# A change to a kernel

A Trainium2 kernel in raw Bass. Each change is traced through the code before it is run; then its result is given, and at the end why.

## The inputs

From the reference program:

~~~python
kernel_name = 'mk_macaron_d1_jaxref_r4_16d556'
_drawn_inputs = setup_inputs
def setup_inputs(seed: int=0):
    np.random.seed(seed)
    _w = jnp.asarray
    def _L0_attn_setup():
        import jax, jax.numpy as jnp
        import numpy as np
        import math
        B, T, D, H = (2, 512, 256, 16)
        DH = D // H
        def rotate_half(x):
            x1 = x[..., ::2]
            x2 = x[..., 1::2]
            return jnp.stack((-x2, x1), axis=-1).reshape(x.shape)
        key = jax.random.key(seed)
        k1, k2, k3 = jax.random.split(key, 3)
        x = jax.random.normal(k1, (B, T, D), dtype=jnp.float32)
        Wqkv = jax.random.normal(k2, (3 * D, D), dtype=jnp.float32) * (1.0 / math.sqrt(D))
        Wo = jax.random.normal(k3, (D, D), dtype=jnp.float32) * (1.0 / math.sqrt(D))
        return {'x': x, 'Wqkv': Wqkv, 'Wo': Wo}
    _L0_attn_in = _L0_attn_setup()
    def _L0_ffn_setup():
        import jax, jax.numpy as jnp
        import numpy as np
        TOP_K = 2
        key = jax.random.key(seed)
        ks = jax.random.split(key, 6)
        B, S, D, E = (8, 1024, 256, 8)
        s = 1.0 / np.sqrt(D)
        return {'x': jax.random.normal(ks[0], (B, S, D), dtype=jnp.float32), 'Wr': jax.random.normal(ks[1], (D, E), dtype=jnp.float32) * s, 'br': jnp.zeros((E,), dtype=jnp.float32), 'W1': jax.random.normal(ks[2], (E, D, D), dtype=jnp.float32) * s, 'b1': jnp.zeros((E, D), dtype=jnp.float32), 'W2': jax.random.normal(ks[3], (E, D, D), dtype=jnp.float32) * s, 'b2': jnp.zeros((E, D), dtype=jnp.float32)}
    _L0_ffn_in = _L0_ffn_setup()
    _d = {'L0_attn_x': _L0_attn_in['x'], 'L0_attn_Wqkv': _L0_attn_in['Wqkv'], 'L0_attn_Wo': _L0_attn_in['Wo'], 'L0_ffn_Wr': _L0_ffn_in['Wr'], 'L0_ffn_br': _L0_ffn_in['br'], 'L0_ffn_W1': _L0_ffn_in['W1'], 'L0_ffn_b1': _L0_ffn_in['b1'], 'L0_ffn_W2': _L0_ffn_in['W2'], 'L0_ffn_b2': _L0_ffn_in['b2']}
    _x0 = _d['L0_attn_x']
    _d['L0_attn_x'] = jax.random.normal(jax.random.fold_in(jax.random.key(seed), 1), (32, 512, 256), dtype=_x0.dtype)
    del _x0
    return _d
def setup_inputs(seed=0):
    import zlib
    import numpy as np
    out = dict(_drawn_inputs(seed))
    spreads = {'L0_ffn_br': (0.0, 0.1), 'L0_ffn_b1': (0.0, 0.1), 'L0_ffn_b2': (0.0, 0.1)}
    factors = {}
    for name, (base, spread) in spreads.items():
        noise = np.random.default_rng([zlib.crc32(name.encode()), seed]).standard_normal(out[name].shape)
        drawn = base * np.exp(spread * noise) if base else spread * noise
        out[name] = jnp.asarray(drawn.astype(out[name].dtype))
    for name, factor in factors.items():
        out[name] = (out[name] * factor).astype(out[name].dtype)
    return out
~~~

## The kernel

This version passes the check below. Parts that the changes do not touch are left out, as marked.

~~~python
from contextlib import ExitStack
import concourse.bass as bass
from concourse import mybir
ALU = mybir.AluOpType
ACT = mybir.ActivationFunctionType
AX_X = mybir.AxisListType.X
F32 = mybir.dt.float32
F16 = mybir.dt.float16
BF16 = mybir.dt.bfloat16
I32 = mybir.dt.int32
U32 = mybir.dt.uint32
P = 128
B, T, D = 32, 512, 256
E, TOP_K = 8, 2
NT = T // P
NC = D // P
EPS = 1e-5
H = 16
DH = D // H
GH = 4
MX_BANK = (0, 1, 0, 1, 2, 0, 1, 2, 0, 1, 2)
TURN_BANK = 2
HALF = 0.5
class At:
    def __init__(self, k, c):
        self.k, self.c = k, c
    def __add__(self, n):
        return At(self.k, self.c + n)
    @property
    def par(self):
        return self.c % 2
    @property
    def half(self):
        return self.k + self.c // 2
    @property
    def b(self):
        return self.k * 2 + self.c
def wait(eng, sem, value):
    if isinstance(value, int) and value <= 0:
        return
    eng.wait_ge(sem, value)
def hold(sp, issue, sem, value):
    if isinstance(value, int) and value <= 0:
        return
    sp.wait_ge(sem, value)
    sp.sem_inc(issue, 1)
class Tables:
    pass
class Split:
    def __init__(self, hi, lo):
        self.hi, self.lo = hi, lo
TERMS = (("hi", "hi"), ("lo", "hi"), ("hi", "lo"))
def over_samples(eng, step):
    step(At(0, 0), first=True, last=False)
    step(At(0, 1), first=False, last=False)
    with eng.Fori(0, (B - 4) // 2) as k:
        step(At(k, 2), first=False, last=False)
        step(At(k, 3), first=False, last=False)
    step(At(0, B - 2), first=False, last=False)
    step(At(0, B - 1), first=False, last=True)
def layernorm_stats(nc, dve, stats_step, stats_done, b, x, stats, pair, ve):
    for t in range(NT):
        ins = nc.vector.bn_stats(stats[:, t, :], x[:, t, :])
    ins.then_inc(stats_step, 1)
    dve.wait_ge(stats_step, 3 * b + 1)
    nc.vector.tensor_tensor(pair[:, 0, :], stats[:, :, 1], stats[:, :, 4], ALU.add)
    nc.vector.tensor_tensor(pair[:, 1, :], stats[:, :, 1], stats[:, :, 4], ALU.subtract)
    nc.vector.tensor_tensor(pair[:, 2, :], stats[:, :, 2], stats[:, :, 5], ALU.add).then_inc(stats_step, 1)
    dve.wait_ge(stats_step, 3 * b + 2)
    nc.vector.tensor_scalar(ve[:, 1, :], pair[:, 0, :], -0.5, None, ALU.mult)
    nc.vector.tensor_tensor(pair[:, 3, :], pair[:, 1, :], pair[:, 1, :], ALU.mult)
    nc.vector.tensor_scalar(pair[:, 4, :], pair[:, 2, :], 1.0 / D, EPS, ALU.mult, ALU.add).then_inc(stats_step, 1)
    dve.wait_ge(stats_step, 3 * b + 3)
    nc.vector.scalar_tensor_tensor(out=ve[:, 0, :], in0=pair[:, 3, :], scalar=0.25, in1=pair[:, 4, :],
                                   op0=ALU.mult, op1=ALU.add).then_inc(stats_done, 1)
def build_tables(nc, tab, W1, W2, b1T, WqkvT, WoT):
    with ExitStack() as ctx:
        sb = lambda n, s, d: ctx.enter_context(nc.sbuf_tensor(n, s, d))
        sem = lambda n: ctx.enter_context(nc.semaphore(n))
# ... lines 80 to 88 left out
        def _(sp):
            sp.dma_start(w1f[:].rearrange("p e (c n) -> p e c n", c=NC),
                         W1.rearrange("e (c p) n -> p e c n", p=P)).then_inc(loaded["w1"], 16)
            sp.dma_start(w2f[:].rearrange("p e (c n) -> p e c n", c=NC),
                         W2.rearrange("e (c p) n -> p e c n", p=P)).then_inc(loaded["w2"], 16)
            sp.dma_start(tab.b1[:], b1T).then_inc(loaded["b1"], 16)
            sp.wait_ge(loaded["b1"], 16)
        @block.scalar
        def _(act):
            act.dma_start(qkvf[:], WqkvT.rearrange("(c p) n -> p c n", p=P)).then_inc(loaded["qkv"], 16)
            act.dma_start(wof[:], WoT.rearrange("(c p) n -> p c n", p=P)).then_inc(loaded["wo"], 16)
            act.wait_ge(loaded["w1"], 16)
            nc.scalar.activation(tab.w1.hi[:], w1f[:], ACT.Copy).then_inc(w1_hi, 1)
            act.wait_ge(loaded["qkv"], 16)
            nc.scalar.activation(tab.qkv.hi[:], qkvf[:], ACT.Copy).then_inc(small_hi, 1)
            act.wait_ge(loaded["wo"], 16)
            nc.scalar.activation(tab.wo.hi[:], wof[:], ACT.Copy).then_inc(small_hi, 1)
        @block.vector
        def _(dve):
            dve.wait_ge(loaded["w2"], 16)
            nc.vector.tensor_copy(tab.w2.hi[:], w2f[:]).then_inc(w2_hi, 1)
            dve.wait_ge(w1_hi, 1)
            nc.vector.tensor_tensor(tab.w1.lo[:], w1f[:], tab.w1.hi[:], ALU.subtract).then_inc(tables_done, 1)
            dve.wait_ge(w2_hi, 1)
            nc.vector.tensor_tensor(tab.w2.lo[:], w2f[:], tab.w2.hi[:], ALU.subtract).then_inc(tables_done, 1)
            dve.wait_ge(small_hi, 2)
            nc.vector.tensor_tensor(tab.qkv.lo[:], qkvf[:], tab.qkv.hi[:], ALU.subtract).then_inc(tables_done, 1)
            nc.vector.tensor_tensor(tab.wo.lo[:], wof[:], tab.wo.hi[:], ALU.subtract).then_inc(tables_done, 1)
            dve.wait_ge(tables_done, 8)
        @block.gpsimd
        def _(pool):
            nc.gpsimd.memset(tab.ident[:], 0.0).then_inc(ident_zeroed, 1)
            nc.gpsimd.memset(tab.minus_half[:], -0.5).then_inc(tables_done, 1)
            nc.gpsimd.memset(tab.quarter[:], HALF / TOP_K).then_inc(tables_done, 1)
            nc.gpsimd.memset(tab.identb[:], 0.0).then_inc(ident_zeroed, 1)
            nc.gpsimd.memset(tab.mask[:], 0.0).then_inc(ident_zeroed, 1)
            pool.wait_ge(ident_zeroed, 3)
            nc.gpsimd.affine_select(out=tab.ident[:], in_=tab.ident[:], compare_op=ALU.not_equal, fill=1.0,
                                    base=0, pattern=[[-1, P]], channel_multiplier=1).then_inc(tables_done, 1)
            nc.gpsimd.affine_select(out=tab.identb[:], in_=tab.identb[:], compare_op=ALU.not_equal, fill=1.0,
                                    base=0, pattern=[[-1, P]], channel_multiplier=1).then_inc(ident_zeroed, 1)
            nc.gpsimd.affine_select(out=tab.mask[:], in_=tab.mask[:], compare_op=ALU.is_ge, fill=-1e30,
                                    base=0, pattern=[[-1, P]], channel_multiplier=1).then_inc(tables_done, 1)
            pool.wait_ge(ident_zeroed, 4)
def ffn_phase(nc, tag, tab, src, dst, Wr, br, b2):
    with ExitStack() as ctx:
        sb = lambda n, s, d: ctx.enter_context(nc.sbuf_tensor(f"{tag}_{n}", s, d))
        pb = lambda n, s, d: ctx.enter_context(nc.psum_tensor(f"{tag}_{n}", s, d))
        sem = lambda n: ctx.enter_context(nc.semaphore(f"{tag}_{n}"))
# ... lines 138 to 185 left out
        def load_x(sp, s):
            hold(sp, issue, xn_done, NT * s.b - NT)
            hold(sp, issue, res_ready, s.b - 1)
            sp.dma_start(x[s.par][:].rearrange("p t d -> p (t d)"),
                         src_v[bass.ds(s.b, 1)].rearrange("b p n -> p (b n)")).then_inc(x_loaded[s.par], 16)
        def route(sp, s, k):
            return sp.value_load(routes[0:1, bass.ds(s.b * TOP_K + k, 1)], min_val=0, max_val=E - 1)
        @block.sync
        def _(sp):
            sp.dma_start(row[:], src[:, 0, :]).then_inc(row_loaded, 16)
            sp.dma_start(wr[:], Wr.rearrange("(c p) e -> p c e", p=P)).then_inc(wr_loaded, 16)
            sp.dma_start(brb[:], br.rearrange("(a e) -> a e", a=1).broadcast_to([B, E])).then_inc(wr_loaded, 16)
            load_x(sp, At(0, 0))
            load_x(sp, At(0, 1))
            sp.wait_ge(r_top, 2)
            sp.dma_start(routes[:].rearrange("a (b k) -> a b k", k=TOP_K), top_i[:, 0:TOP_K]).then_inc(routes_loaded, 16)
            sp.wait_ge(routes_loaded, 16)
            def load_first(s):
                e = [route(sp, s, k) for k in range(TOP_K)]
                hold(sp, issue, h_done, 4 * s.b - 4)
                hold(sp, issue, gelu_done, 8 * s.b - 8)
                for k in range(TOP_K):
                    sp.dma_start(w1[s.par].hi[:, k, :], tab.w1.hi[:, bass.ds(e[k], 1), :]).then_inc(w1_loaded[s.par], 16)
                    sp.dma_start(w1[s.par].lo[:, k, :], tab.w1.lo[:, bass.ds(e[k], 1), :]).then_inc(w1_loaded[s.par], 16)
                    sp.dma_start(b1s[s.par][:, k, :], tab.b1[:, bass.ds(e[k], 1), :]).then_inc(w1_loaded[s.par], 16)
                hold(sp, issue, res_ready, s.b - 1)
                for k in range(TOP_K):
                    sp.dma_start(b2s[s.par][:, k, :], b2[bass.ds(e[k], 1), :].broadcast_to([P, D])).then_inc(b2_loaded[s.par], 16)
                return e
            def load_second(s, e):
                hold(sp, issue, y_done, 2 * s.b - 2)
                for k in range(TOP_K):
                    sp.dma_start(w2[s.par].hi[:, k, :], tab.w2.hi[:, bass.ds(e[k], 1), :]).then_inc(w2_loaded[s.par], 16)
                    sp.dma_start(w2[s.par].lo[:, k, :], tab.w2.lo[:, bass.ds(e[k], 1), :]).then_inc(w2_loaded[s.par], 16)
            load_second(At(0, 0), load_first(At(0, 0)))
            def step(s, last_x):
                e = load_first(s + 1)
                if not last_x:
                    load_x(sp, s + 2)
                load_second(s + 1, e)
                if not (isinstance(s.b, int) and s.b == 0):
                    store(s + -1)
            def store(s):
                hold(sp, issue, out_done, 2 * s.b + 2)
                sp.dma_start(dst_v[bass.ds(s.b, 1)].rearrange("b p n -> p (b n)"),
                             res[s.par][:].rearrange("p t d -> p (t d)")).then_inc(stored[s.par], 16)
            step(At(0, 0), False)
            step(At(0, 1), False)
            with sp.Fori(0, (B - 4) // 2) as k:
                step(At(k, 2), False)
                step(At(k, 3), False)
            step(At(0, B - 2), True)
            store(At(0, B - 2))
            store(At(0, B - 1))
            for i in range(2):
                hold(sp, issue, stored[i], 16 * (B // 2))
        @block.gpsimd
        def _(pool):
            pool.wait_ge(r_stats, 4)
            nc.gpsimd.tensor_tensor(row_rstd[:], row_ve[:, 0:1], tab.minus_half[0:B, 0:1], ALU.pow).then_inc(r_rstd, 1)
            pool.wait_ge(r_rstd, 1)
            nc.gpsimd.tensor_scalar(row_n[:], row[:], row_ve[:, 1:2], row_rstd[:, 0:1], ALU.add, ALU.mult).then_inc(r_norm, 1)
            def norm(s):
                pool.wait_ge(stats_done, s.b + 1)
                nc.gpsimd.tensor_tensor(rstd[:], ve[:, 0, :], tab.minus_half[:, 0:NT], ALU.pow).then_inc(rstd_done, 1)
                wait(pool, xT_done, NC * s.b)
                pool.wait_ge(rstd_done, s.b + 1)
                pool.sem_inc(norm_starts, 1)
                for t in range(NT):
                    nc.gpsimd.tensor_scalar(xn[:, t, :], x[s.par][:, t, :], ve[:, 1, t:t + 1], rstd[:, t:t + 1],
                                            ALU.add, ALU.mult).then_inc(xn_done, 1)
            def residual(s):
                pool.wait_ge(b2_loaded[s.par], 16 * TOP_K * (s.half + 1))
                pool.wait_ge(x_loaded[s.par], 16 * (s.half + 1))
                wait(pool, stored[s.par], 16 * s.half)
                nc.gpsimd.tensor_tensor(b2sum[:], b2s[s.par][:, 0, :], b2s[s.par][:, 1, :], ALU.add).then_inc(b2_step, 1)
                pool.wait_ge(b2_step, 2 * s.b + 1)
                nc.gpsimd.tensor_tensor(b2q[:], b2sum[:], tab.quarter[:], ALU.mult).then_inc(b2_step, 1)
                pool.wait_ge(b2_step, 2 * s.b + 2)
                nc.gpsimd.tensor_tensor(res[s.par][:], x[s.par][:],
                                        b2q[:].rearrange("p (t d) -> p t d", t=1).broadcast_to([P, NT, D]),
                                        ALU.add).then_inc(res_ready, 1)
            norm(At(0, 0))
            def step(s, first, last):
                if not last:
                    norm(s + 1)
                residual(s)
            over_samples(pool, step)
        @block.vector
        def _(dve):
            dve.wait_ge(row_loaded, 16)
            nc.vector.bn_stats(row_stats[:], row[:]).then_inc(r_stats, 1)
            dve.wait_ge(r_stats, 1)
            nc.vector.bn_aggr(row_mv[:], row_stats[:]).then_inc(r_stats, 1)
            dve.wait_ge(r_stats, 2)
            nc.vector.tensor_scalar(row_ve[:, 0:1], row_mv[:, 1:2], EPS, None, ALU.add).then_inc(r_stats, 1)
            nc.vector.tensor_scalar(row_ve[:, 1:2], row_mv[:, 0:1], -1.0, None, ALU.mult).then_inc(r_stats, 1)
            dve.wait_ge(r_T, 1)
            nc.vector.tensor_copy(rowT[:].rearrange("p c b -> p (c b)"), xT_ps[0][:, 0:NC * B]).then_inc(r_Tcopied, 1)
            dve.wait_ge(r_logits, 1)
            dve.wait_ge(wr_loaded, 32)
            nc.vector.tensor_tensor(logits[:], xT_ps[1][0:B, 0:E], brb[:], ALU.add).then_inc(r_Tcopied, 1)
            dve.wait_ge(r_Tcopied, 2)
            nc.vector.max(top[:], logits[:]).then_inc(r_top, 1)
            dve.wait_ge(r_top, 1)
            nc.vector.max_index(top_i[:], top[:], logits[:]).then_inc(r_top, 1)
            def norm_stats(s):
                dve.wait_ge(x_loaded[s.par], 16 * (s.half + 1))
                wait(dve, xn_done, NT * s.b)
                layernorm_stats(nc, dve, stats_step, stats_done, s.b, x[s.par], stats, pair, ve)
            def xT_low(s):
                for c in range(NC):
                    dve.wait_ge(xT_hi, NC * s.b + c + 1)
                    nc.vector.tensor_tensor(xT[s.par].lo[:, c, :], xT_ps[c][:], xT[s.par].hi[:, c, :],
                                            ALU.subtract).then_inc(xT_lo, 1)
            norm_stats(At(0, 0))
            xT_low(At(0, 0))
            norm_stats(At(0, 1))
            def step(s, first, last):
                for j in range(4):
                    dve.wait_ge(gelu_done, 8 * s.b + 2 * j + 2)
                    wait(dve, y_done, 2 * s.b - 2)
                    nc.vector.tensor_tensor(h[s.par].lo[:, j, :], h32[j][:], h[s.par].hi[:, j, :],
                                            ALU.subtract).then_inc(h_lo, 1)
                if not last:
                    xT_low(s + 1)
                if not first:
                    output(s + -1)
                if not (isinstance(s.b, int) and s.b + 2 >= B):
                    norm_stats(s + 2)
            def output(s):
                dve.wait_ge(res_ready, s.b + 1)
                for g in range(2):
                    dve.wait_ge(y_done, 2 * s.b + g + 1)
                    r = res[s.par][:, 2 * g:2 * g + 2, :]
                    nc.vector.scalar_tensor_tensor(out=r, in0=y_ps[g][:], scalar=HALF / TOP_K, in1=r,
                                                   op0=ALU.mult, op1=ALU.add).then_inc(out_done, 1)
            over_samples(dve, step)
            output(At(0, B - 1))
        @block.scalar
        def _(act):
            def xT_high(s):
                for c in range(NC):
                    act.wait_ge(xT_done, NC * s.b + c + 1)
                    wait(act, h_done, 4 * s.b - 4)
                    nc.scalar.activation(xT[s.par].hi[:, c, :], xT_ps[c][:], ACT.Copy).then_inc(xT_hi, 1)
            xT_high(At(0, 0))
            def step(s, first, last):
                act.wait_ge(w1_loaded[s.par], 96 * (s.half + 1))
                wait(act, y_done, 2 * s.b - 2)
                for j in range(4):
                    act.wait_ge(h_done, 4 * s.b + j + 1)
                    wait(act, h_lo, 4 * s.b + j - 3)
                    bias = b1s[s.par][:, j // 2, j % 2:j % 2 + 1]
                    nc.scalar.activation(h32[j][:], h_ps[j][:], ACT.Gelu, bias=bias).then_inc(gelu_done, 1)
                    nc.scalar.activation(h[s.par].hi[:, j, :], h_ps[j][:], ACT.Gelu, bias=bias).then_inc(gelu_done, 1)
                if not last:
                    xT_high(s + 1)
            over_samples(act, step)
        @block.tensor
        def _(pe):
            pe.wait_ge(r_norm, 1)
            for c in range(NC):
                ins = nc.tensor.transpose(xT_ps[0][:, c * B:(c + 1) * B], row_n[:, c * P:(c + 1) * P], tab.ident[0:B, 0:B])
            ins.then_inc(r_T, 1)
            pe.wait_ge(r_Tcopied, 1)
            pe.wait_ge(wr_loaded, 32)
            for c in range(NC):
                ins = nc.tensor.matmul(xT_ps[1][0:B, 0:E], rowT[:, c, :], wr[:, c, :], start=(c == 0), stop=(c == NC - 1))
            ins.then_inc(r_logits, 1)
            pe.wait_ge(r_Tcopied, 2)
            def transposes(s):
                pe.wait_ge(xn_done, NT * (s.b + 1))
                wait(pe, xT_lo, NC * s.b)
                for c in range(NC):
                    for t in range(NT):
                        ins = nc.tensor.transpose(xT_ps[c][:, t * P:(t + 1) * P], xn[:, t, c * P:(c + 1) * P], tab.ident[:])
                    ins.then_inc(xT_done, 1)
            def times_w1(s):
                pe.wait_ge(xT_lo, NC * (s.b + 1))
                pe.wait_ge(w1_loaded[s.par], 96 * (s.half + 1))
                for j in range(4):
                    wait(pe, gelu_done, 8 * s.b + 2 * j - 6)
                    n = 0
                    for c in range(NC):
                        for wp, xp in TERMS:
                            w = (w1[s.par].hi if wp == "hi" else w1[s.par].lo)[:, j // 2, c * D + (j % 2) * P:c * D + (j % 2) * P + P]
                            v = (xT[s.par].hi if xp == "hi" else xT[s.par].lo)[:, c, :]
                            ins = nc.tensor.matmul(h_ps[j][:], w, v, start=(n == 0), stop=(n == 3 * NC - 1))
                            n += 1
                    ins.then_inc(h_done, 1)
            def times_w2(s):
                pe.wait_ge(w2_loaded[s.par], 64 * (s.half + 1))
                pe.wait_ge(h_lo, 4 * (s.b + 1))
                for t in range(NT):
                    if t % 2 == 0:
                        wait(pe, out_done, 2 * s.b + t // 2 - 1)
                    n = 0
                    for j in range(4):
                        for hp, wp in TERMS:
                            v = (h[s.par].hi if hp == "hi" else h[s.par].lo)[:, j, t * P:(t + 1) * P]
                            w = (w2[s.par].hi if wp == "hi" else w2[s.par].lo)[:, j // 2, (j % 2) * D:(j % 2) * D + D]
                            ins = nc.tensor.matmul(y_ps[t // 2][:, t % 2, :], v, w, start=(n == 0), stop=(n == 11))
                            n += 1
                    if t % 2:
                        ins.then_inc(y_done, 1)
            transposes(At(0, 0))
            def step(s, first, last):
                times_w1(s)
                if not last:
                    transposes(s + 1)
                if not first:
                    times_w2(s + -1)
            over_samples(pe, step)
            times_w2(At(0, B - 1))
def attention_phase(nc, tab, src, dst, cos, sin):
    with ExitStack() as ctx:
        sb = lambda n, s, d: ctx.enter_context(nc.sbuf_tensor(f"at_{n}", s, d))
        pb = lambda n, s, d: ctx.enter_context(nc.psum_tensor(f"at_{n}", s, d))
        sem = lambda n: ctx.enter_context(nc.semaphore(f"at_{n}"))
        cos_t, sin_t = sb("cos", [P, T], F32), sb("sin", [P, T], F32)
        zeros = sb("zeros", [H // 2, T], F16)
        ones = sb("ones", [H // 2, T], F16)
        x = sb("x", [P, NT, D], F32)
        xn = sb("xn", [P, NT, D], F32)
# ... lines 411 to 419 left out
        qk = Split(sb("qk_hi", [P, 4, T], F16), sb("qk_lo", [P, 4, T], F16))
        q_stack = [sb(f"q_stack{i}", [P, H, T], F16) for i in range(2)]
        k_stack = [sb(f"k_stack{i}", [P, H // 2, T], F16) for i in range(2)]
        v = [sb(f"v{i}", [P, NT, H, 2 * DH], F32) for i in range(2)]
        mx = [sb(f"mx{i}", [P, GH, NT], F32) for i in range(2)]
# ... lines 425 to 428 left out
        on = [sb(f"on{i}", [P, NT, D], F32) for i in range(2)]
        oT = Split(sb("oT_hi", [P, NC, T], F16), sb("oT_lo", [P, NC, T], F16))
        res = [sb(f"res{i}", [P, NT, D], F32) for i in range(2)]
        st_ps = [pb(f"st_ps{i}", [P, T], F32) for i in range(2)]
        mx_ps = [pb(f"mx_ps{i}", [P, T], F32) for i in range(3)]
        pv_ps = pb("pv_ps", [P, T], F32)
        x_ps = [pb(f"x_ps{i}", [P, T], F32) for i in range(2)]
        image = nc.dram_tensor("qk_image", (4, D, T), F16, kind="Internal").ap()
        tables_loaded, stacks_zeroed, stacks_set, consts_set = sem("tables_loaded"), sem("stacks_zeroed"), sem("stacks_set"), sem("consts_set")
        x_loaded, q_written, k_written, q_stacked = sem("x_loaded"), sem("q_written"), sem("k_written"), sem("q_stacked")
        k_stacked, stats_step, stats_done, rstd_done = sem("k_stacked"), sem("stats_step"), sem("stats_done"), sem("rstd_done")
        xn_starts, xn_done, xT_done, xT_hi = sem("xn_starts"), sem("xn_done"), sem("xT_done"), sem("xT_hi")
        xT_lo, qk_done, rope_in, sin_done = sem("xT_lo"), sem("qk_done"), sem("rope_in"), sem("sin_done")
        rope_done, qk_hi, qk_lo, v_done = sem("rope_done"), sem("qk_hi"), sem("qk_lo"), sem("v_done")
        v_copied, mx_done, max_done, mt_done = sem("v_copied"), sem("mx_done"), sem("max_done"), sem("mt_done")
        mt_copied, st_done, exp_done, masked = sem("mt_copied"), sem("st_done"), sem("exp_done"), sem("masked")
        pv_done, o_copied, o_turned, inverse_done = sem("pv_done"), sem("o_copied"), sem("o_turned"), sem("inverse_done")
        on_done, oT_done, oT_hi, oT_lo = sem("on_done"), sem("oT_done"), sem("oT_hi"), sem("oT_lo")
        o_done, res_done, issue, mask_starts = sem("o_done"), sem("res_done"), sem("issue"), sem("mask_starts")
        res_loaded = [sem(f"res_loaded{i}") for i in range(2)]
        stored = [sem(f"stored{i}") for i in range(2)]
        rows_set = [sem(f"rows_set{i}") for i in range(2)]
        block = ctx.enter_context(nc.Block())
        src_v = src.rearrange("b (t p) d -> b p t d", p=P)
        dst_v = dst.rearrange("b (t p) d -> b p t d", p=P)
        def schedule(eng, slot):
            for g in (2, 3):
                slot(At(0, -2), g)
            for c in range(-1, 3):
                for g in range(4):
                    slot(At(0, c), g)
            with eng.Fori(0, (B - 6) // 2) as k:
                for c in (3, 4):
                    for g in range(4):
                        slot(At(k, c), g)
            for c in range(B - 3, B + 1):
                for g in range(4):
                    slot(At(0, c), g)
            slot(At(0, B + 1), 0)
        def group(G):
            return not isinstance(G, int) or 0 <= G < B * 4
        def sample(s):
            return not isinstance(s.b, int) or 0 <= s.b < B
        def of_group(s, g, lag):
            return s + (g - lag) // 4, (g - lag) % 4
        @block.sync
        def _(sp):
            sp.dma_start(cos_t[:], cos).then_inc(tables_loaded, 16)
            sp.dma_start(sin_t[:], sin).then_inc(tables_loaded, 16)
            sp.wait_ge(stacks_zeroed, 6)
            for i in range(2):
                for par in range(2):
                    sp.dma_start(k_stack[i][64 * par + 48:64 * par + 49, :, :], ones[:]).then_inc(stacks_set, 16)
            sp.wait_ge(stacks_set, 64)
            def read_stack(stack, heads, part, rows):
                for par in range(2):
                    for at, lo in enumerate(rows):
                        img = image[2 * part + lo].rearrange("(j a r) n -> a r j n", a=2, r=DH)[par]
                        sp.dma_start(stack[64 * par + DH * at:64 * par + DH * at + DH, heads(par), :], img).then_inc(
                            k_stacked if part else q_stacked, 16)
            def slot(s, g):
                G = 4 * s.b + g
                if group(G - 1):
                    ps, pg = of_group(s, g, 1)
                    hold(sp, issue, mt_copied, G)
                    for a in range(GH):
                        row = q_stack[ps.par][64 * (a % 2) + 48:64 * (a % 2) + 49, GH * pg + a, :]
                        sp.dma_start(row.rearrange("p (i n) -> p i n", i=NT), mneg[(g - 1) % 2][NT * a:NT * (a + 1), :]).then_inc(rows_set[(g - 1) % 2], 16)
                if g == 0 and sample(s + -2):
                    n = s + -2
                    hold(sp, issue, res_done, 2 * n.b + 2)
                    sp.dma_start(dst_v[bass.ds(n.b, 1)].rearrange("b p t d -> p (b t) d"),
                                 res[n.par][:]).then_inc(stored[n.par], 16)
                if g == 0 and sample(s + -1):
                    n = s + -1
                    hold(sp, issue, stored[n.par], 16 * n.half)
                    sp.dma_start(res[n.par][:],
                                 src_v[bass.ds(n.b, 1)].rearrange("b p t d -> p (b t) d")).then_inc(res_loaded[n.par], 16)
                if g == (1 if not isinstance(s.b, int) or s.b > -2 else 2) and sample(s + 2):
                    n = s + 2
                    hold(sp, issue, xn_done, NT * n.b)
                    sp.dma_start(x[:], src_v[bass.ds(n.b, 1)].rearrange("b p t d -> p (b t) d")).then_inc(x_loaded, 16)
                if g == 1 and sample(s + 1):
                    n = s + 1
                    hold(sp, issue, qk_lo, 4 * n.b + 2)
                    for part, t in ((0, qk.hi), (1, qk.lo)):
                        sp.dma_start(image[part].rearrange("(c p) n -> p c n", p=P), t[:, 0:2, :]).then_inc(q_written, 16)
                if g == 2 and sample(s + 1):
                    n = s + 1
                    hold(sp, issue, st_done, 40 * (n.b - 1))
                    hold(sp, issue, q_written, 32 * (n.b + 1))
                    read_stack(q_stack[n.par], lambda par: slice(par, H, 2), 0, (0, 0, 1))
                    for par in range(2):
                        sp.dma_start(q_stack[n.par][64 * par + 48:64 * par + 49, par::2, :], zeros[:]).then_inc(q_stacked, 16)
                    hold(sp, issue, qk_lo, 4 * n.b + 4)
                    for part, t in ((2, qk.hi), (3, qk.lo)):
                        sp.dma_start(image[part].rearrange("(c p) n -> p c n", p=P), t[:, 2:4, :]).then_inc(k_written, 16)
                if g == 3 and sample(s + 1):
                    n = s + 1
                    hold(sp, issue, k_written, 32 * (n.b + 1))
                    read_stack(k_stack[n.par], lambda par: slice(0, H // 2), 1, (0, 1, 0))
                    hold(sp, issue, k_stacked, 96 * (n.b + 1))
                    hold(sp, issue, q_stacked, 128 * (n.b + 1))
            schedule(sp, slot)
            for i in range(2):
                hold(sp, issue, stored[i], 16 * (B // 2))
        @block.gpsimd
        def _(pool):
            for i in range(2):
                nc.gpsimd.memset(q_stack[i][:], 0.0).then_inc(stacks_zeroed, 1)
                nc.gpsimd.memset(k_stack[i][:], 0.0).then_inc(stacks_zeroed, 1)
            nc.gpsimd.memset(ones[:], 1.0).then_inc(stacks_zeroed, 1)
            nc.gpsimd.memset(zeros[:], 0.0).then_inc(stacks_zeroed, 1)
            def mask(G, at, ap, dims):
                pool.sem_inc(mask_starts, 1)
                nc.gpsimd.affine_select(out=ap, in_=ap, compare_op=ALU.is_ge, fill=0.0, base=0,
                                        pattern=[[0, d] for d in dims] + [[1, P]], channel_multiplier=-1).then_inc(masked, 1)
            def rope(n, t):
                idx = 4 * n.b + t
                pool.wait_ge(rope_in, idx + 1)
                nc.gpsimd.tensor_tensor(by_sin[t % 2][:], swapped[t % 2][:], sin_t[:], ALU.mult).then_inc(sin_done, 1)
                wait(pool, qk_lo, idx - 1)
                pool.wait_ge(sin_done, idx + 1)
                nc.gpsimd.tensor_tensor(rotated[t % 2][:], by_cos[t % 2][:], by_sin[t % 2][:], ALU.add).then_inc(rope_done, 1)
            pool.wait_ge(tables_loaded, 32)
            def slot(s, g):
                G = 4 * s.b + g
                if group(G - 2):
                    pool.wait_ge(exp_done, 10 * (G - 2) + 4)
                    mask(G, 0, probs[:, 0:4, 0:P], (4,))
                if g < 2 and sample(s + 1):
                    rope(s + 1, 2 * g)
                if g == 2 and sample(s + 2):
                    n = s + 2
                    pool.wait_ge(stats_done, n.b + 1)
                    nc.gpsimd.tensor_tensor(rstd[:], ve[:, 0, :], tab.minus_half[:, 0:NT], ALU.pow).then_inc(rstd_done, 1)
                    wait(pool, xT_done, NC * n.b)
                    pool.wait_ge(rstd_done, n.b + 1)
                    pool.sem_inc(xn_starts, 1)
                    for t in range(NT):
                        nc.gpsimd.tensor_scalar(xn[:, t, :], x[:, t, :], ve[:, 1, t:t + 1], rstd[:, t:t + 1],
                                                ALU.add, ALU.mult).then_inc(xn_done, 1)
                if group(G - 2):
                    pool.wait_ge(exp_done, 10 * (G - 2) + 8)
                    mask(G, 1, probs[:, 4:8, 0:P], (4,))
                    mask(G, 2, probs[:, 4:8, 3 * P:4 * P], (4,))
                    pool.wait_ge(exp_done, 10 * (G - 2) + 10)
                    mask(G, 3, probs[:, 8:10, :].rearrange("p c (a n) -> p (c a) n", a=2)[:, :, 0:P], (4,))
                if g < 2 and sample(s + 1):
                    rope(s + 1, 2 * g + 1)
            schedule(pool, slot)
        @block.vector
        def _(dve):
            for i in range(2):
                nc.vector.memset(v[i][:], 1.0).then_inc(consts_set, 1)
            def begin_rope(n, t):
                idx = 4 * n.b + t
                dve.wait_ge(qk_done, idx + 1)
                wait(dve, rope_done, idx - 1)
                nc.vector.tensor_tensor(by_cos[t % 2][:], x_ps[t % 2][:], cos_t[:], ALU.mult)
                nc.vector.stream_shuffle(swapped[t % 2][:], x_ps[t % 2][:], [i ^ 1 for i in range(32)]).then_inc(rope_in, 1)
            def rope_low(n, t):
                dve.wait_ge(qk_hi, 4 * n.b + t + 1)
                wait(dve, q_written if t < 2 else k_written, 32 * n.b)
                nc.vector.tensor_tensor(qk.lo[:, t, :], rotated[t % 2][:], qk.hi[:, t, :], ALU.subtract).then_inc(qk_lo, 1)
            def maxima(s, g, n):
                G = 4 * s.b + g
                dve.wait_ge(mx_done, 11 * G + n + 1)
                if n == 0:
                    wait(dve, mt_done, G - 1)
                bank = mx_ps[MX_BANK[n]]
                out = mx[g % 2]
                if n < 4:
                    o_ap, i_ap = out[:, n, 3:4], bank[:]
                elif n < 8:
                    o_ap, i_ap = out[:, n - 4, 2:3], bank[:, 0:3 * P]
                elif n < 10:
                    a = 2 * (n - 8)
                    o_ap, i_ap = out[:, a:a + 2, 1], bank[:].rearrange("p (a n) -> p a n", a=2)
                else:
                    o_ap, i_ap = out[:, :, 0], bank[:].rearrange("p (a n) -> p a n", a=4)
                nc.vector.tensor_reduce(o_ap, i_ap, AX_X, ALU.max).then_inc(max_done, 1)
            dve.wait_ge(tables_loaded, 32)
            dve.wait_ge(consts_set, 2)
            def normalise_output(s, g):
                G = 4 * s.b + g
                os, og = of_group(s, g, 3)
                turned = pv_ps[:].rearrange("p (i a d) -> p i a d", i=NT, a=GH)
                dve.wait_ge(o_turned, G - 2)
                nc.vector.reciprocal(inverse[:].rearrange("p (i a) -> p i a", i=NT), turned[:, :, :, DH]).then_inc(inverse_done, 1)
                wait(dve, oT_done, NC * (os.b - 1))
                dve.wait_ge(inverse_done, G - 2)
                for i in range(NT):
                    ins = nc.vector.tensor_tensor(
                        on[os.par][:, i, GH * DH * og:GH * DH * (og + 1)].rearrange("p (a d) -> p a d", a=GH),
                        turned[:, i, :, 0:DH],
                        inverse[:, GH * i:GH * i + GH].rearrange("p (a d) -> p a d", d=1).broadcast_to([P, GH, DH]), ALU.mult)
                ins.then_inc(on_done, 1)
            def low_of(lo, hi, n, c, hi_done, lo_done):
                dve.wait_ge(hi_done, NC * n.b + c + 1)
                nc.vector.tensor_tensor(lo[:, c, :], x_ps[c][:], hi[:, c, :], ALU.subtract).then_inc(lo_done, 1)
            def slot(s, g):
                G = 4 * s.b + g
                for n in range(11):
                    if group(G):
                        maxima(s, g, n)
                    if g in (1, 2) and sample(s + 1) and n in (0, 3):
                        rope_low(s + 1, 2 * (g - 1) + (n == 3))
                    if group(G - 3) and n == 5:
                        normalise_output(s, g)
                    if g < 2 and sample(s + 1) and n in (2, 6):
                        begin_rope(s + 1, 2 * g + (n == 6))
                    if g == 2 and sample(s + 2) and n == 1:
                        dve.wait_ge(x_loaded, 16 * ((s + 2).b + 1))
                        wait(dve, xn_done, NT * (s + 2).b)
                        layernorm_stats(nc, dve, stats_step, stats_done, (s + 2).b, x, stats, pair, ve)
                    if g == 3 and sample(s + 2) and n in (1, 2):
                        low_of(xT.lo, xT.hi, s + 2, n - 1, xT_hi, xT_lo)
                    if g == 3 and sample(s + -1) and n in (5, 7):
                        low_of(oT.lo, oT.hi, s + -1, int(n == 7), oT_hi, oT_lo)
                    if g == 3 and sample(s + -1) and n == 10:
                        add_residual(s + -1, 0)
                    if g == 0 and sample(s + -2) and n == 0:
                        add_residual(s + -2, 1)
            def add_residual(n, j):
                dve.wait_ge(res_loaded[n.par], 16 * (n.half + 1))
                dve.wait_ge(o_done, 2 * n.b + j + 1)
                r = res[n.par][:, 2 * j:2 * j + 2, :]
                nc.vector.tensor_tensor(r, x_ps[j][:].rearrange("p (t d) -> p t d", t=2), r, ALU.add).then_inc(res_done, 1)
            schedule(dve, slot)
        @block.scalar
        def _(act):
            def exps(G, cs):
                for c in cs:
                    wait(act, pv_done, 4 * (G - 3) + (1 if c < 4 else 3 if c < 8 else 4))
                    act.wait_ge(st_done, 10 * (G - 2) + c + 1)
                    nc.scalar.activation(probs[:, c, :], st_ps[c % 2][:], ACT.Exp, scale=DH ** -0.5).then_inc(exp_done, 1)
            def rope_high(n, t):
                act.wait_ge(rope_done, 4 * n.b + t + 1)
                wait(act, q_written if t < 2 else k_written, 32 * n.b)
                nc.scalar.activation(qk.hi[:, t, :], rotated[t % 2][:], ACT.Copy).then_inc(qk_hi, 1)
            act.wait_ge(consts_set, 2)
            def high_of(hi, n, c, ps_done, hi_done):
                act.wait_ge(ps_done, NC * n.b + c + 1)
                nc.scalar.activation(hi[:, c, :], x_ps[c][:], ACT.Copy).then_inc(hi_done, 1)
            def slot(s, g):
                G = 4 * s.b + g
                for n in range(10):
                    if group(G - 2):
                        exps(G, [n])
                    if g in (1, 2) and sample(s + 1) and n in (0, 2):
                        rope_high(s + 1, 2 * (g - 1) + (n == 2))
                    if group(G - 1) and n == 1:
                        act.wait_ge(mt_done, G)
                        wait(act, rows_set[(g - 3) % 2], 64 * (2 * s.b + (g - 3) // 2 + 1))
                        nc.scalar.activation(mneg[(g - 1) % 2][:], mx_ps[TURN_BANK][0:NT * GH, 0:P], ACT.Copy, scale=-1.0).then_inc(mt_copied, 1)
                    if group(G - 3) and n == 3:
                        act.wait_ge(pv_done, 4 * (G - 2))
                        wait(act, o_turned, G - 3)
                        nc.scalar.activation(o32[:], pv_ps[:], ACT.Copy).then_inc(o_copied, 1)
                    if g == 3 and sample(s + 2) and n in (0, 1):
                        wait(act, v_done, 2 * (s + 2).b)
                        high_of(xT.hi, s + 2, n, xT_done, xT_hi)
                    if g == 2 and sample(s + 1) and n in (4, 7):
                        v_copy(s + 1, int(n == 7))
                    if g == 3 and sample(s + -1) and n in (4, 5):
                        wait(act, o_done, 2 * (s + -1).b)
                        high_of(oT.hi, s + -1, n - 4, oT_done, oT_hi)
            def v_copy(n, j):
                act.wait_ge(v_done, 2 * n.b + j + 1)
                wait(act, pv_done, 16 * (n.b - 1))
                for t in range(2):
                    ins = nc.scalar.activation(v[n.par][:, 2 * j + t, :, 0:DH],
                                               x_ps[j][:, t * D:(t + 1) * D].rearrange("p (h d) -> p h d", h=H), ACT.Copy)
                ins.then_inc(v_copied, 1)
            schedule(act, slot)
        @block.tensor
        def _(pe):
            def part(t, p):
                return t.hi if p == "hi" else t.lo
            def turn_maxima(s, g):
                G = 4 * s.b + g
                pe.wait_ge(max_done, 11 * G)
                nc.tensor.transpose(mx_ps[TURN_BANK][0:NT * GH, 0:P], mx[(g - 1) % 2][:].rearrange("p a i -> p (a i)"),
                                    tab.ident[:]).then_inc(mt_done, 1)
            def max_scores(s, g, n):
                G = 4 * s.b + g
# ... lines 716 to 725 left out
                for at, a in enumerate(heads):
                    h = GH * g + a
                    nc.tensor.matmul(bank[:, at * w:at * w + w], q_stack[s.par][:, h, i * P:(i + 1) * P],
                                     k_stack[s.par][:, h // 2, 0:w], start=True, stop=False)
                    ins = nc.tensor.matmul(bank[:, at * w + i * P:at * w + w], tab.identb[:], tab.mask[:], start=False, stop=True)
                ins.then_inc(mx_done, 1)
            def scores(s, g, c):
                G = 4 * s.b + g - 2
# ... lines 734 to 741 left out
                for hh, kt, q0, col in work:
                    ins = nc.tensor.matmul(bank[:, col:col + T - q0], k_stack[ss.par][:, hh // 2, kt * P:(kt + 1) * P],
                                           q_stack[ss.par][:, hh, q0:T], start=True, stop=True)
                ins.then_inc(st_done, 1)
            def probs_v(s, g, lag, nth, kt):
                G = 4 * s.b + g - lag
# ... lines 748 to 759 left out
            def project_qk(n, t, half):
# ... lines 761 to 767 left out
                for i, (wp, xp) in enumerate(TERMS):
                    ins = nc.tensor.matmul(x_ps[t % 2][:], part(tab.qkv, wp)[:, int(half), t * P:(t + 1) * P],
                                           part(xT, xp)[:, int(half), :], start=(i == 0 and not half), stop=(i == 2 and half))
                if half:
                    ins.then_inc(qk_done, 1)
            def project_v(n, t):
                if t % 2 == 0:
                    pe.wait_ge(rope_in, 4 * (n.b + 1) - 1 + t // 2)
                i = 0
                for c in range(NC):
                    for xp, wp in TERMS:
                        ins = nc.tensor.matmul(x_ps[t // 2][:, (t % 2) * D:(t % 2) * D + D], part(xT, xp)[:, c, t * P:(t + 1) * P],
                                               part(tab.qkv, wp)[:, c, 2 * D:3 * D], start=(i == 0), stop=(i == 3 * NC - 1))
                        i += 1
                if t % 2:
                    ins.then_inc(v_done, 1)
            def transposes(n):
                pe.wait_ge(xn_done, NT * (n.b + 1))
                wait(pe, v_copied, 2 * n.b)
                for c in range(NC):
                    for t in range(NT):
                        ins = nc.tensor.transpose(x_ps[c][:, t * P:(t + 1) * P], xn[:, t, c * P:(c + 1) * P], tab.ident[:])
                    ins.then_inc(xT_done, 1)
            def turn_output(s, g):
                G = 4 * s.b + g
                pe.wait_ge(o_copied, G - 2)
                for i in range(NT):
                    ins = nc.tensor.transpose(pv_ps[:, i * P:(i + 1) * P], o32[:, i * P:(i + 1) * P], tab.ident[:])
                ins.then_inc(o_turned, 1)
            def transpose_o(n, s):
                pe.wait_ge(on_done, 4 * (n.b + 1))
                if sample(s + 2):
                    pe.wait_ge(xT_lo, NC * (s.b + 3))
                elif sample(s + 1):
                    pe.wait_ge(v_copied, 2 * (s.b + 2))
                else:
                    wait(pe, res_done, 2 * n.b)
                for c in range(NC):
                    for i in range(NT):
                        ins = nc.tensor.transpose(x_ps[c][:, i * P:(i + 1) * P], on[n.par][:, i, c * P:(c + 1) * P], tab.ident[:])
                    ins.then_inc(oT_done, 1)
            def project_o(n, t):
                pe.wait_ge(oT_lo, NC * (n.b + 1))
                i = 0
                for c in range(NC):
                    for op, wp in TERMS:
                        ins = nc.tensor.matmul(x_ps[t // 2][:, (t % 2) * D:(t % 2) * D + D], part(oT, op)[:, c, t * P:(t + 1) * P],
                                               part(tab.wo, wp)[:, c, :], start=(i == 0), stop=(i == 3 * NC - 1))
                        i += 1
                if t % 2:
                    ins.then_inc(o_done, 1)
            def slot(s, g):
                G = 4 * s.b + g
                cur, run = group(G), group(G - 2)
                before = group(G - 3)
                for n in range(11):
                    if run and n < 10:
                        scores(s, g, n)
                    if cur:
                        max_scores(s, g, n)
                    if n == 2 and before:
                        probs_v(s, g, 3, 1, 1)
                    if n == 1 and group(G - 1):
                        turn_maxima(s, g)
                    if n == 2 and before:
                        probs_v(s, g, 3, 2, 3)
                        probs_v(s, g, 3, 3, 2)
                    if n == 5 and before:
                        turn_output(s, g)
                    if g < 2 and sample(s + 1) and n in (0, 1, 4, 5):
                        project_qk(s + 1, 2 * g + (n > 3), half=(n in (1, 5)))
                    if g == 2 and sample(s + 1) and n in (0, 1, 4, 5):
                        project_v(s + 1, (0, 1, 4, 5).index(n))
                    if g == 3 and sample(s + 2) and n == 0:
                        transposes(s + 2)
                    if run and n == 8:
                        probs_v(s, g, 2, 0, 0)
                    if g == 3 and sample(s + -1) and n == 4:
                        transpose_o(s + -1, s)
                    if g == 3 and sample(s + -1) and n >= 9:
                        project_o(s + -1, 2 * (n - 9))
                        project_o(s + -1, 2 * (n - 9) + 1)
            pe.wait_ge(stacks_set, 64)
            schedule(pe, slot)
def program(nc, x, WqkvT, WoT, Wr, br, W1, b1T, W2, b2, cos, sin, out):
    with ExitStack() as ctx:
        sb = lambda n, s, d: ctx.enter_context(nc.sbuf_tensor(n, s, d))
        tab = Tables()
        tab.w1 = Split(sb("w1_hi", [P, E, NC * D], F16), sb("w1_lo", [P, E, NC * D], F16))
        tab.w2 = Split(sb("w2_hi", [P, E, NC * D], F16), sb("w2_lo", [P, E, NC * D], F16))
        tab.b1 = sb("b1_table", [P, E, NC], F32)
        tab.qkv = Split(sb("qkv_hi", [P, NC, 3 * D], F16), sb("qkv_lo", [P, NC, 3 * D], F16))
        tab.wo = Split(sb("wo_hi", [P, NC, D], F16), sb("wo_lo", [P, NC, D], F16))
        tab.ident = sb("ident", [P, P], F32)
        tab.identb = sb("identb", [P, P], BF16)
        tab.mask = sb("mask", [P, P], BF16)
        tab.quarter = sb("quarter", [P, D], F32)
        tab.minus_half = sb("minus_half", [P, NT], F32)
        build_tables(nc, tab, W1, W2, b1T, WqkvT, WoT)
        x1 = nc.dram_tensor("after_ffn1", (B, T, D), F32, kind="Internal").ap()
        x2 = nc.dram_tensor("after_attention", (B, T, D), F32, kind="Internal").ap()
        ffn_phase(nc, "f1", tab, x, x1, Wr, br, b2)
        attention_phase(nc, tab, x1, x2, cos, sin)
        ffn_phase(nc, "f2", tab, x2, out, Wr, br, b2)
_OUT = ((B, T, D), "float32")
def kernel(L0_attn_x, L0_attn_Wqkv, L0_attn_Wo, L0_ffn_Wr, L0_ffn_br, L0_ffn_W1, L0_ffn_b1, L0_ffn_W2, L0_ffn_b2):
    import numpy as np
    import concourse.bacc as bacc
    from concourse.bass_utils import run_bass_kernel_spmd
    freqs = np.exp(np.float32(-np.log(10000.0)) * np.arange(0, DH, 2, dtype=np.float32) / np.float32(DH)).astype(np.float32)
    angles = np.arange(T, dtype=np.float32)[None, :] * freqs[(np.arange(P) % DH) // 2][:, None]
    sign = np.where(np.arange(P) % 2 == 0, -1.0, 1.0).astype(np.float32)[:, None]
    ins = {
        "x": L0_attn_x,
        "WqkvT": np.asarray(L0_attn_Wqkv).T,
        "WoT": np.asarray(L0_attn_Wo).T,
        "Wr": L0_ffn_Wr,
        "br": L0_ffn_br,
        "W1": L0_ffn_W1,
        "b1T": np.asarray(L0_ffn_b1).reshape(E, NC, P).transpose(2, 0, 1),
        "W2": L0_ffn_W2,
        "b2": L0_ffn_b2,
        "cos": np.cos(angles).astype(np.float32),
        "sin": (np.sin(angles) * sign).astype(np.float32),
    }
    nc = bacc.Bacc("TRN2", target_bir_lowering=False, num_devices=1)
    arrays, args = {}, []
    for name, a in ins.items():
        a = np.ascontiguousarray(a)
        arrays[f"in_{name}"] = a
        args.append(nc.dram_tensor(f"in_{name}", a.shape, mybir.dt.from_np(a.dtype), kind="ExternalInput").ap())
    args.append(nc.dram_tensor("out_0", _OUT[0], mybir.dt.from_np(np.dtype(_OUT[1])), kind="ExternalOutput").ap())
# ... lines 900 to 903 left out
~~~

## The check

Each version is built for the chip and then run in the instruction-level simulator with its race detector on. The run must end, and the outputs must be finite and agree with the reference within bounds. A version can fail by a data race, a semaphore race, a deadlock, NaN or inf, wrong values, a read of memory that it has not written, or a refusal by the build. The simulator fills memory that was never written with NaN and refuses most reads of bytes that still belong to an earlier tile.

## Change 1, to the kernel above

~~~diff
--- before.py
+++ after.py
@@ -20,6 +20,7 @@
 GH = 4
 MX_BANK = (0, 1, 0, 1, 2, 0, 1, 2, 0, 1, 2)
 TURN_BANK = 2
+FIRST_SLOT = -6
 HALF = 0.5
 class At:
     def __init__(self, k, c):
@@ -267,9 +268,9 @@
                                         ALU.add).then_inc(res_ready, 1)
             norm(At(0, 0))
             def step(s, first, last):
+                residual(s)
                 if not last:
                     norm(s + 1)
-                residual(s)
             over_samples(pool, step)
         @block.vector
         def _(dve):
@@ -475,11 +476,6 @@
         def _(sp):
             sp.dma_start(cos_t[:], cos).then_inc(tables_loaded, 16)
             sp.dma_start(sin_t[:], sin).then_inc(tables_loaded, 16)
-            sp.wait_ge(stacks_zeroed, 6)
-            for i in range(2):
-                for par in range(2):
-                    sp.dma_start(k_stack[i][64 * par + 48:64 * par + 49, :, :], ones[:]).then_inc(stacks_set, 16)
-            sp.wait_ge(stacks_set, 64)
             def read_stack(stack, heads, part, rows):
                 for par in range(2):
                     for at, lo in enumerate(rows):
@@ -488,6 +484,12 @@
                             k_stacked if part else q_stacked, 16)
             def slot(s, g):
                 G = 4 * s.b + g
+                if isinstance(G, int) and G == FIRST_SLOT + 1:
+                    sp.wait_ge(stacks_zeroed, 6)
+                    for i in range(2):
+                        for par in range(2):
+                            sp.dma_start(k_stack[i][64 * par + 48:64 * par + 49, :, :], ones[:]).then_inc(stacks_set, 16)
+                    sp.wait_ge(stacks_set, 64)
                 if group(G - 1):
                     ps, pg = of_group(s, g, 1)
                     hold(sp, issue, mt_copied, G)
@@ -534,9 +536,6 @@
                 hold(sp, issue, stored[i], 16 * (B // 2))
         @block.gpsimd
         def _(pool):
-            for i in range(2):
-                nc.gpsimd.memset(q_stack[i][:], 0.0).then_inc(stacks_zeroed, 1)
-                nc.gpsimd.memset(k_stack[i][:], 0.0).then_inc(stacks_zeroed, 1)
             nc.gpsimd.memset(ones[:], 1.0).then_inc(stacks_zeroed, 1)
             nc.gpsimd.memset(zeros[:], 0.0).then_inc(stacks_zeroed, 1)
             def mask(G, at, ap, dims):
@@ -642,6 +641,10 @@
                         dve.wait_ge(x_loaded, 16 * ((s + 2).b + 1))
                         wait(dve, xn_done, NT * (s + 2).b)
                         layernorm_stats(nc, dve, stats_step, stats_done, (s + 2).b, x, stats, pair, ve)
+                if isinstance(G, int) and G == FIRST_SLOT:
+                    for i in range(2):
+                        nc.vector.memset(q_stack[i][:], 0.0).then_inc(stacks_zeroed, 1)
+                        nc.vector.memset(k_stack[i][:], 0.0).then_inc(stacks_zeroed, 1)
                     if g == 3 and sample(s + 2) and n in (1, 2):
                         low_of(xT.lo, xT.hi, s + 2, n - 1, xT_hi, xT_lo)
                     if g == 3 and sample(s + -1) and n in (5, 7):
@@ -819,6 +822,8 @@
             def slot(s, g):
                 G = 4 * s.b + g
                 cur, run = group(G), group(G - 2)
+                if isinstance(G, int) and G == 0:
+                    pe.wait_ge(stacks_set, 64)
                 before = group(G - 3)
                 for n in range(11):
                     if run and n < 10:
@@ -847,7 +852,6 @@
                     if g == 3 and sample(s + -1) and n >= 9:
                         project_o(s + -1, 2 * (n - 9))
                         project_o(s + -1, 2 * (n - 9) + 1)
-            pe.wait_ge(stacks_set, 64)
             schedule(pe, slot)
 def program(nc, x, WqkvT, WoT, Wr, br, W1, b1T, W2, b2, cos, sin, out):
     with ExitStack() as ctx:
~~~

### Trace

**Step 1. The diff, hunk by hunk.**
- Constant `FIRST_SLOT = -6` is added.
- FFN Pool `step`: `residual(s)` now precedes `norm(s + 1)`. It touches b2sum, b2q, res, xn, rstd and `res_ready`, `xn_done`, `stored`.
- Attention SP: the wait on `stacks_zeroed` 6, four DMAs of `ones` into k_stack rows and the wait on `stacks_set` 64 leave the preamble and enter `slot` at G == -5.
- Attention Pool: the four memsets of q_stack and k_stack are removed. The memsets of ones and zeros stay.
- Attention DVE `slot`: an `if isinstance(G, int) and G == FIRST_SLOT:` block with four memsets is inserted, before the `low_of` and `add_residual` lines.
- Attention PE: the `stacks_set` wait moves to G == 0.

**Step 2. FFN Pool order: can it deadlock?** The order is now norm(0), residual(0), norm(1), residual(1), and so on.
- First trip: residual(0) waits `b2_loaded[0]` 32 and `x_loaded[0]` 16. SP issues both from `load_x(At(0,0))` and `load_first(At(0,0))`, whose holds are all at or below zero. SP's route read before that needs `r_top` 2, which comes from DVE, PE and the Pool prologue, not from residual. It passes.
- Middle trip, s=4: residual(4) waits `stored[0]` 32, the stores of samples 0 and 2. Store(2) is in SP step(3), after load_first(4) (`res_ready` 3), load_x(5) (`res_ready` 4 and `xn_done` 16) and load_second(4) (`y_done` 6). Residuals 0 to 3 and norms 0 to 3 are done. `y_done` 6 needs times_w2(2), in PE step(3) after transposes(4), which needs norm(4). That norm is in Pool step(3), ahead of residual(4). Output(2) is in DVE step(3), after xT_low(4), and also needs only norm(4).
- Does norm(4), now behind residual(3), close a loop? Residual(3) waits `stored[1]` 16, store(1) in SP step(2), which needs times_w2(1) in PE step(2) after transposes(3), hence norm(3). That is already done.
- Last trip: residual(31) follows norm(31), and `last` skips a further norm. No cycle.

**Step 3. FFN reuse after the swap.** The x buffer is reloaded only after `hold(sp, issue, xn_done, NT * s.b - NT)` and `hold(sp, issue, res_ready, s.b - 1)`, which count both Pool readers. b2sum and b2q still have one norm between consecutive residuals, and `b2_step` orders the chain. rstd is rewritten after `stats_done` s+1, which DVE gives only after `wait(dve, xn_done, NT * s.b)`. The swap leaves these protections in place.

**Step 4. Stack initialisation: is the count still reached?** `stacks_zeroed` needs 6. Pool supplies 2 (ones, zeros) and DVE supplies 4 at G = -6. `schedule` starts with `slot(At(0, -2), 2)`, and 4·(-2)+2 = -6, so the block does run once. Before it, at n == 1, DVE waits `x_loaded` 16. SP issues that load at G = -6, where s.b = -2 selects g == 2, with no hold above zero. SP reaches its `stacks_zeroed` wait only in the next slot, G = -5. No cycle here. In `schedule`'s Fori G is not an int, so `isinstance` keeps the block out. The memset writes F16 into SBUF on VectorE, which is legal.

**Step 5. Are the moved stack waits early enough?** SP's first read_stack into q_stack[0] is at s.b = -1, g = 2 (G = -2), after its own wait on `stacks_set` at G = -5. The first printed PE reads of the stacks, in max_scores, are under `cur`, so G ≥ 0, and the new PE wait stands before the n loop at G == 0. This closes.

**Step 6. What does the inserted DVE block do to the lines after it?** The new `if` sits at the indentation of `for n in range(11):`, so it ends that loop. Its body is one level deeper, the same level at which the old lines inside the n loop stand. The following lines are therefore parsed as the body of the new `if`:
- `if g == 3 and sample(s + 2) and n in (1, 2): low_of(xT.lo, ...)`
- `if g == 3 and sample(s + -1) and n in (5, 7): low_of(oT.lo, ...)`
- `if g == 3 ... n == 10: add_residual(s + -1, 0)`
- `if g == 0 ... n == 0: add_residual(s + -2, 1)`

The syntax is valid, and `n` is 10 after the loop, so Python raises nothing.

**Step 7. Do those four ever execute?** They run only with G == -6, where g = 2. Conditions g == 3 and g == 0 are all false. In every slot (G = -5, G = 3, the Fori slots, the last at B+1) the outer condition is false. So DVE emits no `low_of` and no `add_residual` in attention. No other printed code increments `xT_lo`, `oT_lo` or `res_done`; all three stay at 0.

**Step 8. Who waits on them?** Printed waits:
- PE `transpose_o` for s.b = 1: `pe.wait_ge(xT_lo, NC * (s.b + 3))` = 8, never met.
- PE `project_o`: `pe.wait_ge(oT_lo, NC * (n.b + 1))` = 2 for sample 0, never met.
- SP at s.b = 2, g = 0: `hold(sp, issue, res_done, 2 * n.b + 2)` = 2, never met.

Each blocks its queue for ever. The stores of x2 also hang on this, and the second FFN is never reached.

**Step 9. Can something be met sooner?** PE first reads xT.lo in project_qk(0, ...), in slot G = -4. Its wait lines are left out. If a wait on `xT_lo` is there, PE stops there, `qk_done` stays 0, and DVE stops in begin_rope at `dve.wait_ge(qk_done, idx + 1)`. If none were there, the matmul would read xT.lo, which nobody writes: an unwritten read before the hang. The unseen lines decide this. The printed v path gives no own wait on `xT_lo`, only one on `rope_in`, which depends on project_qk having run. The printed low part must be ordered before PE reads by something in that chain, so a stall is the likelier case.

**Step 10. Weighing.** The FFN swap and the moved stack set-up close. The captured `low_of` and `add_residual` calls are certain on every schedule: three semaphores lose all their increments while PE and SP still wait on them. The forecast is that the first FFN completes and the attention phase stops for ever, most likely at PE's first projection. An unwritten read of xT.lo is the lesser alternative.

Verdict before the run: it deadlocks (chance of passing: 1 in 100).

### Result

The version deadlocked.

~~~text
DeadlockException: Deadlock detected!
simulate(): machine quiescent with 58 timeline(s) still parked — deadlock:
  core 0 I-2062: parked on SemWait { wait: SyncWait { sync_type: semaphore, id: 168, ant_name: Some("at_qk_lo"), wait_mode: sem_ge_imm, wait_value: Some(2), wait_reg: None }, receive_overhead_ns: 0 }
  core 0 I-2680: parked on SemWait { wait: SyncWait { sync_type: semaphore, id: 164, ant_name: Some("at_rope_in"), wait_mode: sem_ge_imm, wait_value: Some(1), wait_reg: None }, receive_overhead_ns: 35 }
  core 0 I-3399: parked on SemWait { wait: SyncWait { sync_type: semaphore, id: 163, ant_name: Some("at_qk_done"), wait_mode: sem_ge_imm, wait_value: Some(1), wait_reg: None }, receive_overhead_ns: 7 }
[cut]
~~~

## Trying a fix

Steps 6 to 9 found it: no low_of runs. SP waits at_qk_lo 2, Pool at_rope_in 1 and DVE at_qk_done 1, all for sample 0's projection; PE's entry is cut, likely at xT_lo. The memset block belongs after the n loop.

~~~diff
--- before.py
+++ after.py
@@ -642,8 +642,4 @@
                         wait(dve, xn_done, NT * (s + 2).b)
                         layernorm_stats(nc, dve, stats_step, stats_done, (s + 2).b, x, stats, pair, ve)
-                if isinstance(G, int) and G == FIRST_SLOT:
-                    for i in range(2):
-                        nc.vector.memset(q_stack[i][:], 0.0).then_inc(stacks_zeroed, 1)
-                        nc.vector.memset(k_stack[i][:], 0.0).then_inc(stacks_zeroed, 1)
                     if g == 3 and sample(s + 2) and n in (1, 2):
                         low_of(xT.lo, xT.hi, s + 2, n - 1, xT_hi, xT_lo)
@@ -654,4 +650,8 @@
                     if g == 0 and sample(s + -2) and n == 0:
                         add_residual(s + -2, 1)
+                if isinstance(G, int) and G == FIRST_SLOT:
+                    for i in range(2):
+                        nc.vector.memset(q_stack[i][:], 0.0).then_inc(stacks_zeroed, 1)
+                        nc.vector.memset(k_stack[i][:], 0.0).then_inc(stacks_zeroed, 1)
             def add_residual(n, j):
                 dve.wait_ge(res_loaded[n.par], 16 * (n.half + 1))
~~~

The four calls return to the n loop, so xT_lo, oT_lo and res_done rise again. The memsets still run once, at G = -6, and stacks_zeroed reaches 2 + 4 = 6 before SP's stack DMAs. The remaining risk is the FFN swap: residual(s) no longer follows norm(s + 1), whose x load waited for the previous res_ready. Chance of passing: 72 in 100.

The patched version passed the check.

The pass confirms that the patch cures the fault: the four calls are back under the `n` loop and the memsets run once after it, at G = -6. It adds no wait and gives up no part of the change. The FFN swap that the forecast doubted passed in the same run, but no run tested it alone. PE's wait at `xT_lo` was a guess at left-out lines. The patched version was not run on a chip.

## Why change 1 failed

The rule is Python's: a line at the indentation of `for n in range(11):` ends that loop, and deeper lines after it belong to the new statement. Before the change the two `low_of` and two `add_residual` lines stood directly in the loop, so each slot tested them with its own `g` and every `n`.

By the code, a chip would hang too, since the printed waits on `res_done` and `oT_lo` could never be met there either. That was not run.

The trace in hindsight. The forecast was right. Steps 6 and 7 decided it, and they hold.

The three waits of step 8 are real, but they lie later than the point where the run stopped.

Step 9 rested on left-out lines of `project_qk`. The result favours the early stall, since DVE is parked on `at_qk_done` and no unwritten read is reported. The failing run also reached attention, so the first FFN, with its swapped `residual` and `norm`, got through without a deadlock. The moved `stacks_set` set-up was closed in steps 4 and 5, and the patched version keeps it and passes.

Step 3 holds when it says that `b2_step` orders the chain. `b2_step` does not count the last read of `b2q`, in the add that increments `res_ready`. But between that read and the next residual's write of `b2q` Pool waits for `b2_step`, raised by the `b2sum` add, which Pool issues after that read. All these operands start at partition 0, so each Q7 core reads and then writes its own partitions in that order.

To carry over. When a block is inserted at a loop's own indentation in the middle of its body, check which following lines now belong to the new block, and list the semaphores that only those lines increment.
